# A change to a kernel

A Trainium2 kernel in raw Bass. Each change is traced through the code before it is run; then its result is given, and at the end why.

## The inputs

From the reference program:

~~~python
kernel_name = 'mk_flamingo_gated_d1_seqx_r4_231fa4'
~~~

The reference program's inputs, by name, type and shape:

~~~text
x: float32 [8, 512, 256]
ctx_1024: float32 [8, 512, 256]
g_xattn: float32 [1]
g_ffn: float32 [1]
L0_xattn_Wq: float32 [256, 256]
L0_xattn_Wkv: float32 [256, 512]
L0_xattn_Wout: float32 [256, 256]
L0_xattn_bout: float32 [256]
L0_ffn_w_red: float32 [256, 16]
L0_ffn_wg: float32 [8, 16]
L0_ffn_w1: float32 [8, 256, 1024]
L0_ffn_b1: float32 [8, 1024]
L0_ffn_w2: float32 [8, 1024, 256]
L0_ffn_b2: float32 [8, 256]
~~~

## The kernel

This version passes the check below. Parts that the changes do not touch are left out, as marked.

~~~python
from contextlib import ExitStack
import concourse.bass as bass
from concourse import mybir
F32 = mybir.dt.float32
BF16 = mybir.dt.bfloat16
I32 = mybir.dt.int32
U32 = mybir.dt.uint32
ALU = mybir.AluOpType
ACT = mybir.ActivationFunctionType
AX = mybir.AxisListType
P = 128
B, T, D = 8, 512, 256
TM = 512
KEYS = TM + T
HEADS, DH = 16, 16
QUADS = 4
HQ = HEADS // QUADS
CH = 8
PK = 16 * 2 * HQ
NB = T // P
KB = KEYS // P
KC = D // P
HALVES = 2
COLS = T + KEYS
# ... lines 25 to 31 left out
E, FF, GD = 8, 1024, 16
FC = FF // P
TOK = B * T
WIDE = KC * 2 * FF
# ... lines 36 to 40 left out
FIRST_TABLE = 18
TILES = 39
U = 4
NOTOK = 1 << 20
# ... lines 45 to 50 stand in the diff
        self.sem, self.base, self.n = sem, base, 0
    def add(self, ins, k=1):
        ins.then_inc(self.sem, k)
        self.n += k
        return ins
    def wait(self, eng):
        eng.wait_ge(self.sem, self.base + self.n)
class Ring:
    def __init__(self, depth, before, names):
        self.depth, self.before = depth, before
# ... lines 61 to 65 left out
    def bank(self, kind, *name):
        return self.at[kind][name] % self.depth
    def count(self, b, kind, *name):
        return self.start(b, kind[0]) + self.at[kind][name] + 1
# ... lines 70 to 76 left out
def peel(count, body):
    for p in range(count):
        body(p)
def wait(eng, sem, value):
    if not isinstance(value, int) or value > 0:
        eng.wait_ge(sem, value)
# ... lines 83 to 85 left out
def row_products(pe, c, ar, ps, q, h, i):
    nk = TM + (i + 1) * P
    mine = ar.qs[q][0:SROWS, h, i * P:(i + 1) * P]
    pe.matmul(ps[:, 0:TM], mine, ar.ks[q][0:SROWS, h, 0:TM], start=True, stop=True)
    pe.matmul(ps[:, TM:nk], mine, ar.ks[q][0:SROWS, h, TM:nk], start=True, stop=False)
    return pe.matmul(ps[:, nk - P:nk], c["identb"][:], c["mask_q"][:], start=False, stop=True)
def row_maximum(dve, c, ps, q, h, i):
    return dve.tensor_reduce(c[f"nm{q % 2}"][:, i, h:h + 1], ps[:, 0:TM + (i + 1) * P], AX.X, ALU.max, negate=True)
class Arena:
    def __init__(self, s, nc, c):
        NQ, NK, NV = HQ * T, HQ * KEYS, KB * HQ * 32 * 2
# ... lines 97 to 119 left out
def project(nc, c, ar, x, ctx, wq, wkv, parts_d, v_d, before):
    with ExitStack() as s:
        def sb(name, shape, dt):
            return s.enter_context(nc.sbuf_tensor(name, shape, dt))
        def sem(name):
            return s.enter_context(nc.semaphore(name))
# ... lines 126 to 142 left out
        w_in = sem("w_in")
        x_in = [sem(f"x_in{p}") for p in range(2)]
        stat_done, mean_done, var_done, rstd_done, norm_done = (
            sem(n) for n in ("stat_done", "mean_done", "var_done", "rstd_done", "norm_done"))
        tr_done, tr_out = sem("tr_done"), sem("tr_out")
        qk_done, first_out, rest_out, second_out, third_out = (
            sem(n) for n in ("qk_done", "first_out", "rest_out", "second_out", "third_out"))
        v_done, v_out = sem("v_done"), sem("v_out")
        ones_set = sem("ones_set")
        passed_pool, passed_dve = sem("passed_pool1"), sem("passed_dve1")
        part_st, v_st = ar.part_st, ar.v_st
        early_done, early_read = sem("early_done"), sem("early_read")
# ... lines 155 to 170 left out
        def load(sp, b, p):
# ... lines 172 to 181 left out
        with nc.Block() as block:
# ... lines 183 to 276 left out
            def _(act):
                def columns(b, p, t):
                    act.wait_ge(tr_done, 4 * b + t + 1)
                    half, k = t // 2, t % 2
                    act.activation(xcT[p][:, k, half * 512:(half + 1) * 512], psT[t % 2], ACT.Copy).then_inc(tr_out, 1)
# ... lines 282 to 288 left out
                def second(i, p, u):
                    b, hf, k = 2 * i + p, u // 3, ORDER[u % 3]
                    act.wait_ge(rest_out, UN * b + u + 1)
                    act.activation(part[p][hf][:, 1, k * 512:(k + 1) * 512], rest[u % 2][:], ACT.Copy).then_inc(second_out, 1)
# ... lines 293 to 318 left out
            def _(pe):
                def columns(i, p, t):
# ... lines 321 to 325 left out
                    wait(pe, tr_out, 4 * b + t - 1)
# ... lines 327 to 330 left out
                def body(i, p, last):
                    b = 2 * i + p
                    after = (i + p, 1 - p)
                    pe.wait_ge(tr_out, 4 * b + 2)
                    for u in range(UN):
                        hf, k = u // 3, ORDER[u % 3]
                        if u == 1:
                            pe.wait_ge(tr_out, 4 * b + 4)
                        wait(pe, rest_out, UN * b + u - 2)
                        for kc in range(KC):
                            w = wq_s[:, kc, hf * P:(hf + 1) * P] if k == 0 else wkv_s[:, kc, hf * P:(hf + 1) * P]
                            cols = slice(TM, KEYS) if k == 0 else slice((k - 1) * 512, k * 512)
                            ins = pe.matmul(psQ[u % 3], w, xcT[p][:, kc, cols], start=kc == 0, stop=kc == KC - 1)
# ... lines 344 to 350 left out
                    for t in range(4):
                        wait(pe, v_out, 4 * b + t - 1)
                        for n in range(2):
                            for kc in range(KC):
                                ins = pe.matmul(psV[t % 2][:, n, :], xcT[p][:, kc, (2 * t + n) * P:(2 * t + n + 1) * P],
                                                wkv_s[:, kc, D:2 * D], start=kc == 0, stop=kc == KC - 1)
# ... lines 357 to 371 left out
class Tail:
    def __init__(self, s, nc):
        def sb(name, shape, dt):
            return s.enter_context(nc.sbuf_tensor(name, shape, dt))
        def sem(name):
            return s.enter_context(nc.semaphore(name))
        self.raw = [sb(f"raw{p}", [P, T], F32) for p in range(2)]
        self.pk = [sb(f"pk{k}", [P, T], F32) for k in range(KC)]
        self.ot = [sb(f"ot{k}", [P, T], F32) for k in range(KC)]
        self.lc = sb("lc", [P, T // CH], F32)
        self.li = sb("li", [P, T // CH], F32)
        self.xres = sb("xres", [P, NB, D], F32)
        self.row = sb("row", [P, NB, ROW], F32)
        self.st = sb("st2", [P, NB, 6], F32)
        self.mv = sb("mv2", [P, NB, 2], F32)
# ... lines 387 to 393 stand in the diff
        self.ex = sb("ex", [P, NB, E], F32)
        self.esum = sb("esum", [P, NB], F32)
        self.einv = sb("einv", [P, NB], F32)
# ... lines 397 to 400 left out
        self.cumr = sb("cumr", [P, NB, E], F32)
# ... lines 402 to 416 left out
        self.tr = sb("tr", [1, FULL], F32)
        self.tr2 = sb("tr2", [1, FULL], F32)
        self.pk_in = [sem(f"pk_in{p}") for p in range(2)]
        (self.o_out, self.l_inv, self.r_in, self.ot_done, self.xb_done, self.l_in, self.l_st, self.x_in, self.chain, self.ve_done,
         self.rstd_done, self.ex_done, self.hn_done, self.idx_ready, self.row_out, self.step, self.pad_set, self.pad_ready,
         self.pad_out, self.dummy_out, self.table_done, self.passed_pool, self.passed_dve) = (
            sem(n) for n in ("o_out", "l_inv", "r_in", "ot_done", "xb_done", "l_in", "l_st", "xres_in", "chain", "ve_done",
                             "rstd2_done", "ex_done", "hn2_done", "idx_ready", "row_out", "step2", "pad_set", "pad_ready",
                             "pad_out", "dummy_out", "table_done", "passed_pool4", "passed_dve4"))
class Pieces:
    def __init__(self, bank, done, read, count, reused):
        self.bank, self.done, self.read, self.count, self.reused = bank, done, read, count, reused
# ... lines 429 to 441 left out
def spread(sp, tl, inv_d, tb, k):
    sp.wait_ge(tl.l_st, 16 * (tb + 1))
    for h in range(P // DH):
        o = P // DH * k + h
        sp.dma_start(tl.hT[DH * h:DH * (h + 1), k, :], inv_d[o:o + 1, :].to_broadcast([DH, T])).then_inc(tl.r_in, 16)
# ... lines 447 to 452 left out
def divide(pool, c, tl, tb):
    pool.wait_ge(tl.x_in, 16 * (tb + 1))
    pool.tensor_tensor(tl.xres[:], tl.xres[:], c["boutb"][:].unsqueeze(1).to_broadcast([P, NB, D]), ALU.add).then_inc(tl.xb_done, 1)
    pool.wait_ge(tl.r_in, 16 * (P // DH) * KC * (tb + 1))
    for k in range(KC):
        pool.tensor_tensor(tl.ot[k][:], tl.pk[k][:], tl.hT[:, k, :], ALU.mult).then_inc(tl.ot_done, 1)
def scatter(pool, tl, rows_d, tb):
    pool.wait_ge(tl.idx_ready, tb + 1)
    pool.sem_inc(tl.passed_pool, 1)
    for n in range(NB):
        pool.indirect_dma_start(rows_d[:, :], bass.IndirectOffsetOnAxis(ap=tl.slots[n][:, 0:1], axis=0),
                                tl.row[:, n, :], None).then_inc(tl.row_out, 16)
# ... lines 465 to 467 left out
def tail_vector(dve, c, tl, tb, p):
    k = Count(tl.chain, N_T * tb)
    row, lg, lmax, cand, cmin, oh = tl.row, tl.lg, tl.lmax, tl.cand, tl.cmin, tl.oh
    bc = lambda a: a.unsqueeze(2).to_broadcast([P, NB, E])
    bank = lambda j: p.bank(j)[:, 0:NB * E].rearrange("p (n e) -> p n e", e=E)
# ... lines 473 to 487 stand in the diff
    def mean():
        k.wait(dve)
        dve.sem_inc(tl.passed_dve, 1)
# ... lines 491 to 494 left out
    def scalars():
        dve.wait_ge(tl.rstd_done, tb + 1)
        k.wait(dve)
        dve.tensor_copy(row[:, :, D:D + 1], tl.rs[:].unsqueeze(2))
# ... lines 499 to 507 stand in the diff
        k.add(dve.tensor_tensor(tl.dif[:], lg[:], bc(lmax[:]), ALU.subtract))
        assert k.n == C_DIF
        k.add(dve.tensor_tensor(tl.eq[:], lg[:], bc(lmax[:]), ALU.is_equal))
    def candidates():
        k.wait(dve)
        k.add(dve.scalar_tensor_tensor(cand[:], tl.eq[:], -float(E), c["eiota"][:], ALU.mult, ALU.add))
    def least():
        k.wait(dve)
        k.add(dve.tensor_reduce(cmin[:], cand[:], AX.X, ALU.min))
    def one_hot():
# ... lines 518 to 520 left out
    def total():
        dve.wait_ge(tl.ex_done, tb + 1)
        k.add(dve.tensor_reduce(tl.esum[:], tl.ex[:], AX.X, ALU.add))
    def inverse():
        k.wait(dve)
        k.add(dve.reciprocal(tl.einv[:], tl.esum[:]))
    def score():
# ... lines 528 to 538 stand in the diff
        k.add(dve.tensor_reduce(tl.slot[:], tl.pick[:], AX.X, ALU.add))
    def slot_ints():
        k.wait(dve)
        for n in range(NB):
            ins = dve.tensor_copy(tl.slots[n][:], tl.slot[:, n:n + 1])
# ... lines 544 to 570 stand in the diff
        pe.matmul(ps[:, 0:NB * E], c["before"][:], o, start=True, stop=False, skip_group_check=True)
        for m in range(1, NB):
            pe.matmul(ps[:, m * E:NB * E], c["onesb"][:], o[:, 0:(NB - m) * E], start=False, stop=False,
                      skip_group_check=True)
        for m in range(NB):
            ins = pe.matmul(ps[:, NB * E:NB * E + E], c["onesb"][:], o[:, m * E:(m + 1) * E], start=False,
                            stop=m == NB - 1, skip_group_check=True)
# ... lines 578 to 587 stand in the diff
    for n in (2 * half, 2 * half + 1):
        ins = act.activation(tl.xres[:, n, :], tl.row[:, n, 0:D], ACT.Identity, bias=tl.row[:, n, D + 1:D + 2],
                             scale=tl.row[:, n, D:D + 1])
    ins.then_inc(tl.hn_done, 1)
# ... lines 592 to 594 left out
def tile_table(dve, c, tl, k, second):
    n, lo = (TILES - FULL, FULL) if second else (FULL, 0)
    ge, gs = (a[:, 0:n * E].rearrange("p (t e) -> p t e", e=E) for a in (tl.ge, tl.gs))
    te, tr, tr2, tf = tl.te[:, 0:n], tl.tr[:, 0:n], tl.tr2[:, 0:n], c["tf"][:, 0:n]
    took, over = tl.took[:, 0:E], tl.took[:, 1:E + 1]
    def whole():
        k.add(dve.tensor_tensor(tl.cf[:], c["run"][0:1, :], c["base"][0:1, :], ALU.subtract))
# ... lines 602 to 631 left out
    def reached():
        k.wait(dve)
        k.add(dve.tensor_tensor(ge, tf.unsqueeze(2).to_broadcast([1, n, E]),
                                tl.end[:].unsqueeze(1).to_broadcast([1, n, E]), ALU.is_ge))
        k.wait(dve)
        k.add(dve.tensor_reduce(te, ge, AX.X, ALU.add))
        k.add(dve.tensor_tensor(gs, ge, tl.skip[:].unsqueeze(1).to_broadcast([1, n, E]), ALU.mult))
# ... lines 639 to 656 left out
class Feed:
    def __init__(self, s, nc, c, rows_d, w1s_d):
# ... lines 659 to 661 left out
        self.row = [c["W1"][:, lo + 2 * ROW * r:lo + 2 * ROW * (r + 1)].bitcast(F32) for r in range(U)]
        self.row_in = [s.enter_context(nc.semaphore(f"row_in{r}")) for r in range(U)]
        self.own_in = [s.enter_context(nc.semaphore(f"own_in{p}")) for p in range(2)]
    def load_row(self, sp, t, r):
        first_row = sp.value_load(self.c["tile_r"][0:1, bass.ds(t, 1)], min_val=0, max_val=DUMMY)
        sp.dma_start(self.row[r], self.rows_d[bass.ds(first_row, P), :]).then_inc(self.row_in[r], 16)
# ... lines 668 to 671 left out
def attend(nc, c, ar, tl, feed, x, w1, b1, w2, parts_d, v_d, w1s_d, sums_d, inv_d, rows_d):
    N_M = 2
    PRO = 6 * HQ - EARLY
    with ExitStack() as s:
        def sb(name, shape, dt):
            return s.enter_context(nc.sbuf_tensor(name, shape, dt))
        def sem(name):
            return s.enter_context(nc.semaphore(name))
        qs, ks, vq, stk_in, v_in = ar.qs, ar.ks, ar.vq, ar.stk_in, ar.v_in
        pr = [c[f"wide{p}"][:].rearrange("p (h n) -> p h n", h=HQ) for p in range(2)]
        raw, xres = tl.raw, tl.xres
        stage = [sb(f"stage{p}", [P, FF], F32) for p in range(2)]
        w1p = [c["W2"][:, ((E - 1) * KC + k) * 2 * FF:((E - 1) * KC + k + 1) * 2 * FF].rearrange("p (s n) -> p s n", s=2)
               for k in range(KC)]
        nm = [c[f"nm{p}"] for p in range(2)]
        mp = sb("mp", [P, NB, 2, HQ], BF16)
        mT = [sb(f"mT{p}", [MROWS, T], BF16) for p in range(2)]
        b1n = raw[1][0:E * FC, 0:P]
        psA = [s.enter_context(nc.psum_tensor(f"psA{p}", [P, KEYS], F32)) for p in range(2)]
        psS = [s.enter_context(nc.psum_tensor(f"psS{p}", [P, 512], F32)) for p in range(3)]
        psO = s.enter_context(nc.psum_tensor("psO", [P, 512], F32))
        stage_in = [sem(f"stage_in{p}") for p in range(2)]
        w_hi, w_lo = sem("w_hi"), sem("w_lo")
        w1_st = [sem(f"w1_st{k}") for k in range(KC)]
        bias_in = sem("bias_in")
        row_done, row_read = sem("row_done"), sem("row_read")
        col_done, col_read = sem("col_done"), sem("col_read")
        pv_done, cleared = sem("pv_done"), sem("cleared")
        shift_made, shift_in = sem("shift_made"), sem("shift_in")
        passed_sp, passed_pool, passed_dve = sem("passed_sp2"), sem("passed_pool2"), sem("passed_dve2")
# ... lines 702 to 707 left out
        def width(bank):
            kb, q0, at = bank[-1]
            return at + T - q0
        def ahead(q, u, last):
            d = 1 if u < 8 else 2
            if last and q + d >= QUADS:
# ... lines 714 to 721 stand in the diff
                if ahead(q, u, last):
                    yield "max", q, u
                if not first and (q, u) in TAIL_ROW:
                    yield "tail", TAIL_ROW[q, u]
        def col_names(first, last):
            for q, u in STEPS:
# ... lines 728 to 731 left out
                if not first and (q, u) in TAIL_COL:
                    yield "tail", TAIL_COL[q, u]
        rows_r = Ring(2, PRO, row_names)
# ... lines 735 to 744 stand in the diff
            body(0, True, False)
            with eng.Fori(1, B - 1) as b:
                body(b, False, False)
            body(B - 1, False, True)
        with nc.Block() as block:
            @block.sync
            def _(sp):
                def load_x(b):
                    sp.dma_start(xres[:], x[bass.ds(b, 1)].rearrange("a (n p) d -> p (a n) d", p=P)).then_inc(tl.x_in, 16)
                def send_shift(q, read):
                    sp.wait_ge(col_read, read)
                    src = mT[q % 2]
                    sp.dma_start(qs[q][SROWS:SROWS + MROWS, :, :],
                                 src[:].unsqueeze(1).to_broadcast([MROWS, HQ, T])).then_inc(shift_in, 16)
# ... lines 759 to 776 left out
                def body(b, first, last):
                    kind = (first, last)
                    for q in range(QUADS):
                        n = b * QUADS + q
                        bn, qn = (b, q + 3) if q == 0 else (b + 1, q - 1)
                        if q == 0 or not last:
                            wait(sp, col_done, cols_r.start(b, first) if q == 0 else cols_r.count(b, kind, "exp", q - 1, 15, 0))
# ... lines 784 to 786 left out
                        if q == 1 and not first:
                            sp.wait_ge(tl.ot_done, KC * b)
                        if not (first and q == 0):
                            repack(sp, tl, sums_d, n - 1, (q - 1) % QUADS)
                        if q == 0 and not first:
# ... lines 792 to 798 stand in the diff
                            store_w1(b, q - 1)
                        if not (last and q == QUADS - 1):
                            send_shift((q + 1) % QUADS, cols_r.count(b, kind, "shift", q))
                        if q == 0 and not first:
                            store_inverses(sp, tl, inv_d, b - 1)
                            for k in range(KC):
# ... lines 805 to 807 left out
                for k in range(KC):
# ... lines 809 to 816 left out
            def _(pool):
                def clear(b, kind, q, g):
                    for k, at in enumerate((0, 512) if g == 2 else (0, 2 * P)):
                        diagonal = pr[g % 2][:, :, at:at + P]
                        pool.wait_ge(col_read, cols_r.count(b, kind, "exp", q, 4 * g + 3, k if g == 2 else 0))
# ... lines 822 to 839 left out
                def body(b, first, last):
                    kind = (first, last)
                    for q in range(QUADS):
# ... lines 843 to 845 left out
                        elif q in (1, 2):
# ... lines 847 to 863 left out
            def _(dve):
                def maxima(filled, ps, q, h, i):
                    dve.wait_ge(row_done, filled)
                    row_maximum(dve, c, ps, q, h, i).then_inc(row_read, 1)
                def shift(q, n, read, taken):
                    dve.wait_ge(row_read, read)
                    wait(dve, col_done, taken)
# ... lines 871 to 875 left out
                dve.wait_ge(tl.pad_set, 1)
                dve.memset(tl.pad[:, D + 3:D + 4].bitcast(I32), NOTOK).then_inc(tl.pad_set, 1)
                for w in range(PRO):
# ... lines 879 to 886 stand in the diff
                    assert first or len(parts) == len(TAIL_DVE)
                    for q in range(QUADS):
                        for u in range(16):
                            if u == 8 and not (last and q == QUADS - 1):
                                if q > 0:
                                    taken = cols_r.count(b, kind, "shift", q - 1)
                                else:
                                    taken = 1 if first else cols_r.count(b - 1, (False, False), "shift", QUADS - 1)
                                shift(q + 1, b * QUADS + q + 1, rows_r.count(b, kind, "max", q, 7), taken)
                            a = ahead(q, u, last)
                            if a:
                                maxima(rows_r.count(b, kind, "max", q, u), psA[rows_r.bank(kind, "max", q, u)], q + a[0], a[1], a[2])
                            if (q, u) == (0, 12) and not first:
                                inverse_sums(dve, tl, b - 1)
                            if not first:
                                for part, place in zip(parts, TAIL_DVE):
# ... lines 903 to 909 stand in the diff
            @block.scalar
            def _(act):
                act.wait_ge(col_done, 1)
                act.activation(mT[0][:], psS[0][0:MROWS, :], ACT.Copy).then_inc(col_read, 1)
                act.wait_ge(col_done, 2)
                act.activation(c["b1T"][:], psS[1][:, 0:E * FC], ACT.Copy).then_inc(col_read, 1)
                def body(b, first, last):
                    kind = (first, last)
                    for q in range(QUADS):
                        n = b * QUADS + q
                        for g in range(4):
                            for h in range(HQ):
# ... lines 922 to 924 left out
                                for k, bank in enumerate(banks(g)):
                                    act.wait_ge(col_done, cols_r.count(b, kind, "exp", q, u, k))
                                    act.activation(pr[g % 2][:, h, 512 * k:512 * k + width(bank)],
                                                   psS[cols_r.bank(kind, "exp", q, u, k)][:, 0:width(bank)], ACT.Exp).then_inc(col_read, 1)
                                if u == 2 and not (first and q == 0):
# ... lines 930 to 932 left out
                                    act.activation(raw[(q - 1) % 2][:], psO[:], ACT.Copy).then_inc(tl.o_out, 1)
                                if u == SHIFT_AT and not (last and q == QUADS - 1):
                                    qq = (q + 1) % QUADS
                                    act.wait_ge(col_done, cols_r.count(b, kind, "shift", q))
                                    wait(act, shift_in, 16 * n)
                                    act.activation(mT[qq % 2][:], psS[cols_r.bank(kind, "shift", q)][0:MROWS, :], ACT.Copy).then_inc(col_read, 1)
                                if not first:
                                    if (q, u) in ((2, 6), (2, 7)):
                                        normal(act, tl, b - 1, u - 6)
                                    if (q, u) in TAIL_COL:
                                        tail_copy(act, tl, pieces(b, kind), TAIL_COL[q, u])
# ... lines 944 to 948 left out
                act.activation(raw[1][:], psO[:], ACT.Copy).then_inc(tl.o_out, 1)
            @block.tensor
            def _(pe):
                def row_scores(ps, reused, q, h, i):
                    wait(pe, row_read, reused)
                    row_products(pe, c, ar, ps, q, h, i).then_inc(row_done, 1)
                def shift_rows(n, ps, reused):
                    pe.wait_ge(shift_made, N_M * (n + 1))
                    wait(pe, col_read, reused)
                    for i in range(NB):
                        ins = pe.matmul(ps[0:MROWS, i * P:(i + 1) * P], mp[:, i].rearrange("p a h -> p (a h)"), c["identb"][:],
                                        start=True, stop=True)
                    ins.then_inc(col_done, 1)
                def key_scores(b, kind, q, u, k):
                    wait(pe, col_read, cols_r.reused(b, kind, "exp", q, u, k))
                    ps, h = psS[cols_r.bank(kind, "exp", q, u, k)], u % HQ
# ... lines 965 to 968 left out
                    ins.then_inc(col_done, 1)
                def values(n, exped, q, g, parts=(0, 1)):
                    pe.wait_ge(col_read, exped)
# ... lines 972 to 980 left out
                for w in range(PRO):
# ... lines 982 to 984 left out
                    row_scores(psA[w % 2], w - 1, q, h, i)
                    if EARLY + w == 19:
                        shift_rows(0, psS[0], 0)
                pe.wait_ge(bias_in, 16)
                pe.transpose(psS[1][:, 0:E * FC], b1n, c["ident"][0:E * FC, 0:E * FC]).then_inc(col_done, 1)
                def body(b, first, last):
                    kind = (first, last)
                    for q in range(QUADS):
                        n = b * QUADS + q
                        pe.wait_ge(shift_in, 16 * (n + 1))
                        for g in range(4):
                            for h in range(HQ):
# ... lines 997 to 1000 left out
                                if a:
# ... lines 1002 to 1005 left out
                                    row_scores(psA[rows_r.bank(kind, "max", q, u)], rows_r.reused(b, kind, "max", q, u), aq, ah, i)
                                if not first and (q, u) in TAIL_ROW:
                                    tail_tensor(pe, c, tl, b - 1, pieces(b, kind), TAIL_ROW[q, u])
                                if h == 1:
                                    if g == 0 and not (first and q == 0):
                                        if q > 0:
                                            exped = cols_r.count(b, kind, "exp", q - 1, 15, 0)
                                        else:
                                            exped = cols_r.start(b, False)
# ... lines 1015 to 1018 left out
                                if g > 0 and h in (1, 3):
                                    values(n, cols_r.count(b, kind, "exp", q, 4 * g - 1, 1), q, g - 1, (h // 2,))
                                if u == SHIFT_AT and not (last and q == QUADS - 1):
                                    shift_rows(n + 1, psS[cols_r.bank(kind, "shift", q)], cols_r.reused(b, kind, "shift", q))
                                if not first and (q, u) in TAIL_COL:
                                    tail_tensor(pe, c, tl, b - 1, pieces(b, kind), TAIL_COL[q, u])
                iterate(pe, body)
                values(B * QUADS - 1, cols_r.count(B - 1, END, "exp", QUADS - 1, 15, 0), QUADS - 1, 3)
def setup(nc, c, g_x, g_f, wout, bout, w_red, wg, first_loads, fill):
    with ExitStack() as s:
        def sb(name, shape, dt):
            return s.enter_context(nc.sbuf_tensor(name, shape, dt))
# ... lines 1031 to 1036 stand in the diff
        wn2 = sb("wn2", [E, 1], F32)
        wn3 = sb("wn3", [E, 1], F32)
        wgn = sb("wgn", [E, GD], F32)
        ints = sb("ints", [P, 64], I32)
        ints_t = sb("ints_t", [1, TILES], I32)
# ... lines 1042 to 1047 stand in the diff
            @block.sync
            def _(sp):
# ... lines 1050 to 1056 stand in the diff
                sp.wait_ge(wload, 32)
                sp.wait_ge(load, 64)
            @block.gpsimd
            def _(pool):
                pool.memset(c["ident"][:], 0.0).then_inc(built, 1)
                pool.memset(c["identb"][:], 0.0).then_inc(built, 1)
                pool.memset(c["mask_q"][:], 0.0).then_inc(built, 1)
                pool.memset(c["before"][:], 1.0).then_inc(built, 1)
                pool.memset(c["onesb"][:], 1.0)
                pool.memset(c["mhalf"][:], -0.5).then_inc(built, 1)
                pool.wait_ge(built, 5)
                for m in (c["ident"], c["identb"]):
                    pool.affine_select(out=m[:], in_=m[:], compare_op=ALU.not_equal, fill=1.0, base=0,
                                       pattern=[[-1, P]], channel_multiplier=1).then_inc(built, 1)
# ... lines 1071 to 1089 left out
            def _(dve):
# ... lines 1091 to 1094 left out
                dve.tensor_copy(c["run"][:], ints[:, 32:40])
                dve.tensor_copy(c["base"][:], ints[:, 32:40])
                dve.tensor_copy(c["tokf"][:], ints[:, 40:40 + NB])
                dve.wait_ge(load, 64)
# ... lines 1099 to 1106 left out
                dve.tensor_scalar(wgn[:], wg_s[:], wn[:, 0:1], None, ALU.mult).then_inc(scaled, 1)
                dve.wait_ge(tanh_done, 1)
                dve.tensor_copy(c["tgf"][:], tg[:, 1:2])
                dve.wait_ge(wload, 32)
                dve.tensor_scalar(c["boutb"][:], c["boutb"][:], tg[:, 0:1], None, ALU.mult)
# ... lines 1112 to 1137 stand in the diff
        def sem(name):
            return s.enter_context(nc.semaphore(name))
        W2, b1T = c["W2"], c["b1T"]
        own, row, row_in, own_in = feed.own, feed.row, feed.row_in, feed.own_in
# ... lines 1142 to 1145 left out
        hh = [sb(f"hh{p}", [P, KC, 2, P], BF16) for p in range(2)]
# ... lines 1147 to 1151 left out
        psE = s.enter_context(nc.psum_tensor("fE", [P, 512], F32))
        psH = [s.enter_context(nc.psum_tensor(f"fH{p}", [P, 4, P], F32)) for p in range(4)]
        psY = [s.enter_context(nc.psum_tensor(f"fY{p}", [P, 512], F32)) for p in range(2)]
        stored = [sem(f"stored{r}") for r in range(U)]
        bias_in = sem("b2_in")
        end_done, end_read = sem("end_done"), sem("end_read")
        (hn_done, tr_done, hi_out, lo_out, h_done, g_done, ghi_done, glo_done, y_done, y_sum, res_done, passed_pool) = (
            sem(n) for n in ("hn_done", "tr_done", "hi_out", "lo_out", "h_done", "g_done", "ghi_done", "glo_done",
                             "y_done", "y_sum", "res_done", "passed_pool3"))
        passed_sp = sem("passed_sp3")
        pieces = Pieces(lambda j: psE, lambda j: end_done, lambda j: end_read, lambda j: j + 1, lambda j: j)
# ... lines 1163 to 1177 left out
        with nc.Block() as block:
            @block.sync
            def _(sp):
# ... lines 1181 to 1190 left out
                def body(i, r):
# ... lines 1192 to 1201 left out
                    if isinstance(i, int):
                        if t == 2:
                            collect(sp, tl, sums_d, LAST)
                        if t == 3:
# ... lines 1206 to 1212 stand in the diff
                tiles(sp, body)
            @block.gpsimd
            def _(pool):
                def body(i, r):
# ... lines 1217 to 1220 left out
                    if isinstance(i, int):
                        t = U * i + r
                        if t == 2:
# ... lines 1224 to 1230 stand in the diff
                    pool.wait_ge(stored[r], 16 * ((TILES + U - 1 - r) // U))
            @block.scalar
            def _(act):
                def high(i, r):
                    act.wait_ge(tr_done, U * i + r + 1)
                    act.activation(hh[r % 2][:, :, 0, :], psT[:, 0:D].rearrange("p (k n) -> p k n", k=KC),
                                   ACT.Copy).then_inc(hi_out, 1)
# ... lines 1238 to 1242 left out
                                             bias=b1T[:, bass.ds(e * FC + f, 1)])
                    ins.then_inc(g_done, 1)
                def body(i, r):
# ... lines 1246 to 1254 stand in the diff
                    gelu(e, i, r, 0)
                    after = ahead(i, r, 1)
                    if after:
                        high(*after)
                    gelu(e, i, r, 1)
                    if isinstance(i, int):
                        if t == 10:
# ... lines 1262 to 1269 stand in the diff
            @block.vector
            def _(dve):
                def norm(i, r):
                    dve.wait_ge(row_in[r], 16 * (i + 1))
                    dve.tensor_scalar(hn[r % 2][:], row[r][:, 0:D], row[r][:, D:D + 1], row[r][:, D + 1:D + 2],
                                      ALU.mult, ALU.add).then_inc(hn_done, 1)
                def low(i, r):
                    dve.wait_ge(hi_out, U * i + r + 1)
                    dve.tensor_tensor(hh[r % 2][:, :, 1, :], psT[:, 0:D].rearrange("p (k n) -> p k n", k=KC),
# ... lines 1279 to 1286 left out
                def result(i, r):
# ... lines 1288 to 1296 left out
                    dve.wait_ge(y_sum, t + 1)
                    wait(dve, stored[r], 16 * i)
                    dve.tensor_copy(ids[r][:], row[r][:, D + 3:D + 4].bitcast(U32))
# ... lines 1300 to 1306 stand in the diff
                def body(i, r):
                    for k in at(VECTOR_START, i, r):
                        parts[k]()
# ... lines 1310 to 1314 left out
                    for k in at(VECTOR_MID, i, r):
# ... lines 1316 to 1321 left out
                    elif not isinstance(i, int) or i > 0:
                        result(i - 1, U - 1)
                    for k in at(VECTOR_END, i, r):
                        parts[k]()
                    if isinstance(i, int):
# ... lines 1327 to 1333 stand in the diff
                norm(0, 0)
                norm(0, 1)
                low(0, 0)
# ... lines 1337 to 1339 left out
            def _(pe):
                def rows_T(i, r):
                    pe.wait_ge(hn_done, U * i + r + 1)
                    for k in range(KC):
                        ins = pe.transpose(psT[:, k * P:(k + 1) * P], hn[r % 2][:, k * P:(k + 1) * P], c["ident"][:])
                    ins.then_inc(tr_done, 1)
                def hidden(r, j):
                    p = r % 2
                    for k in range(4):
                        f, n = 4 * j + k, 0
                        for kc in range(KC):
                            for a, b in ((0, 0), (0, 1), (1, 0)):
                                n += 1
                                ins = pe.matmul(psH[2 * p + j][:, k, :], own[p][:, kc, a, f * P:(f + 1) * P],
                                                hh[p][:, kc, b, :], start=n == 1, stop=n == 3 * KC)
# ... lines 1355 to 1365 left out
                def body(i, r):
# ... lines 1367 to 1373 left out
                    if isinstance(i, int) and t in PIECE_MID:
                        tail_tensor(pe, c, tl, LAST, pieces, PIECE_MID[t])
# ... lines 1376 to 1385 left out
                    if isinstance(i, int) and t in PIECE_END:
                        tail_tensor(pe, c, tl, LAST, pieces, PIECE_END[t])
# ... lines 1388 to 1391 left out
def build(nc, x, ctx_1024, g_xattn, g_ffn, wq, wkv, wout, bout, w_red, wg, w1, b1, w2, b2, out):
    parts_d = nc.dram_tensor("qk_parts", (B, HALVES, 3, P, COLS), BF16, kind="Internal").ap()
    v_d = nc.dram_tensor("v_quads", (B, P, QUADS * KB * HQ * 32), F32, kind="Internal").ap()
    w1s_d = nc.dram_tensor("w1_split", (E, P, KC, 2, FF), BF16, kind="Internal").ap()
    sums_d = nc.dram_tensor("sums", (HEADS, T), F32, kind="Internal").ap()
    inv_d = nc.dram_tensor("inv_sums", (HEADS, T), F32, kind="Internal").ap()
    rows_d = nc.dram_tensor("sorted_rows", (DUMMY + P, ROW), F32, kind="Internal").ap()
    with ExitStack() as s:
        c = {}
        for name, shape, dt in (("ident", [P, P], F32), ("identb", [P, P], BF16), ("mask_q", [P, P], BF16),
# ... lines 1402 to 1408 stand in the diff
        ar = Arena(s, nc, c)
        for p in range(2):
            c[f"nm{p}"] = s.enter_context(nc.sbuf_tensor(f"nm{p}", [P, NB, HQ], F32))
        c["sel"] = s.enter_context(nc.sbuf_tensor("sel", [P, HQ], BF16))
        project(nc, c, ar, x, ctx_1024, wq, wkv, parts_d, v_d,
                lambda first_loads, fill: setup(nc, c, g_xattn, g_ffn, wout, bout, w_red, wg, first_loads, fill))
# ... lines 1415 to 1417 left out
        tl = Tail(s, nc)
# ... lines 1419 to 1423 left out
def kernel(**inputs):
# ... lines 1425 to 1434 left out
    out = nc.dram_tensor("out_0_dram", (B, T, D), _mybir.dt.float32, kind="ExternalOutput").ap()
# ... lines 1436 to 1438 left out
~~~

## The check

Each version is built for the chip and then run in the instruction-level simulator with its race detector on. The run must end, and the outputs must be finite and agree with the reference within bounds. A version can fail by a data race, a semaphore race, a deadlock, NaN or inf, wrong values, a read of memory that it has not written, or a refusal by the build. The simulator fills memory that was never written with NaN and refuses most reads of bytes that still belong to an earlier tile.

## Change 1, to the kernel above

~~~diff
--- before.py
+++ after.py
@@ -45,6 +45,7 @@
 QUAD = HQ * T + HQ * KEYS + KB * HQ * 32 * 2
 N_T = 17
 C_MEAN, C_SCAL, C_DIF, C_OH = 4, 5, 7, 11
+X_PIECES, T_PIECES, LOGITS, RANKS = (0, 1, 2), (3, 4), 5, 6
 MASKED = -1e30
 class Count:
     def __init__(self, sem, base=0):
@@ -387,7 +388,6 @@
         self.ve = sb("ve2", [P, NB], F32)
         self.rs = sb("rs2", [P, NB], F32)
         self.hT = sb("hT", [P, KC, T], F32)
-        self.redT = sb("redT", [GD, T], F32)
         self.lg = sb("lg", [P, NB, E], F32)
         self.lmax = sb("lmax", [P, NB], F32)
         self.dif = sb("dif", [P, NB, E], F32)
@@ -473,15 +473,17 @@
     def x1(n):
         if n == 0:
             dve.wait_ge(tl.xb_done, tb + 1)
+        m = 2 if n == 2 else 1
         dve.wait_ge(p.done(n), p.count(n))
-        dve.tensor_tensor(row[:, n, 0:D], p.bank(n)[:, 0:D], tl.xres[:, n, :], ALU.add).then_inc(p.read(n), 1)
+        dve.tensor_tensor(row[:, n:n + m, 0:D], p.bank(n)[:, 0:m * D].rearrange("p (n d) -> p n d", d=D), tl.xres[:, n:n + m, :],
+                          ALU.add).then_inc(p.read(n), 1)
     def token():
-        dve.wait_ge(p.read(3), p.count(3))
+        dve.wait_ge(p.read(2), p.count(2))
         k.add(dve.tensor_copy(row[:, :, D + 3:D + 4].bitcast(I32), c["tokf"][:].unsqueeze(2)))
         k.wait(dve)
         k.add(dve.tensor_scalar(c["tokf"][:], c["tokf"][:], float(T), None, ALU.add))
     def stats(n):
-        dve.wait_ge(p.read(n), p.count(n))
+        dve.wait_ge(p.read(min(n, 2)), p.count(min(n, 2)))
         ins = dve.bn_stats(tl.st[:, n, :], row[:, n, 0:D])
         if n == NB - 1:
             k.add(ins)
@@ -499,9 +501,7 @@
         k.add(dve.scalar_tensor_tensor(row[:, :, D + 1:D + 2], tl.mv[:, :, 0:1], -1.0, tl.rs[:].unsqueeze(2), ALU.mult, ALU.mult))
         assert k.n == C_SCAL
     def logits():
-        dve.wait_ge(p.done(7), p.count(7))
-        dve.tensor_copy(lg[:], bank(7)).then_inc(p.read(7), 1)
-        dve.wait_ge(p.read(7), p.count(7))
+        dve.wait_ge(p.read(LOGITS), p.count(LOGITS))
         k.add(dve.tensor_reduce(lmax[:], lg[:], AX.X, ALU.max))
     def differ():
         k.wait(dve)
@@ -528,11 +528,11 @@
         k.wait(dve)
         k.add(dve.tensor_scalar(row[:, :, D + 2:D + 3], tl.einv[:].unsqueeze(2), c["tgf"][:, 0:1], None, ALU.mult))
     def ranks():
-        dve.wait_ge(p.done(8), p.count(8))
+        dve.wait_ge(p.done(RANKS), p.count(RANKS))
         run = c["run"]
-        k.add(dve.tensor_tensor(tl.cumr[:], bank(8), run[:].unsqueeze(1).to_broadcast([P, NB, E]), ALU.add))
-        k.wait(dve)
-        dve.tensor_tensor(run[:], run[:], p.bank(8)[:, NB * E:NB * E + E], ALU.add).then_inc(p.read(8), 1)
+        k.add(dve.tensor_tensor(tl.cumr[:], bank(RANKS), run[:].unsqueeze(1).to_broadcast([P, NB, E]), ALU.add))
+        k.wait(dve)
+        dve.tensor_tensor(run[:], run[:], p.bank(RANKS)[:, NB * E:NB * E + E], ALU.add).then_inc(p.read(RANKS), 1)
         k.add(dve.tensor_tensor(tl.pick[:], tl.cumr[:], oh[:], ALU.mult))
     def slot_sum():
         k.wait(dve)
@@ -544,27 +544,27 @@
         ins.then_inc(tl.idx_ready, 1)
         assert k.n == N_T, k.n
     return [lambda: x1(0), lambda: stats(0), lambda: x1(1), lambda: stats(1), lambda: x1(2), lambda: stats(2),
-            lambda: x1(3), token, lambda: stats(3), mean, scalars, logits, differ, candidates, least, one_hot, total, inverse,
+            token, lambda: stats(3), mean, scalars, logits, differ, candidates, least, one_hot, total, inverse,
             score, ranks, slot_sum, slot_ints]
 def tail_tensor(pe, c, tl, tb, p, j):
     wait(pe, p.read(j), p.reused(j))
     ps = p.bank(j)
-    if j < 4:
+    if j in X_PIECES:
         pe.wait_ge(tl.ot_done, KC * tb + KC)
-        for k in range(KC):
-            ins = pe.matmul(ps[:, 0:D], tl.ot[k][:, j * P:(j + 1) * P], c["wout"][:, k, :], start=k == 0, stop=k == KC - 1)
-    elif j < 6:
+        for m in range(2 if j == 2 else 1):
+            for k in range(KC):
+                ins = pe.matmul(ps[:, m * D:(m + 1) * D], tl.ot[k][:, (j + m) * P:(j + m + 1) * P], c["wout"][:, k, :],
+                                start=k == 0, stop=k == KC - 1)
+    elif j in T_PIECES:
         pe.wait_ge(tl.hn_done, 2 * tb + 2)
+        k = j - T_PIECES[0]
         for n in range(NB):
-            ins = pe.transpose(ps[:, n * P:(n + 1) * P], tl.xres[:, n, (j - 4) * P:(j - 3) * P], c["ident"][:])
-    elif j == 6:
-        pe.wait_ge(p.read(5), p.count(5))
-        for k in range(KC):
-            ins = pe.matmul(ps[0:GD, :], c["wred"][:, k, :], tl.hT[:, k, :], start=k == 0, stop=k == KC - 1)
-    elif j == 7:
-        pe.wait_ge(p.read(6), p.count(6))
+            ins = pe.transpose(ps[:, n * P:(n + 1) * P], tl.xres[:, n, k * P:(k + 1) * P], c["ident"][:])
+    elif j == LOGITS:
+        pe.wait_ge(p.read(T_PIECES[1]), p.count(T_PIECES[1]))
         for n in range(NB):
-            ins = pe.matmul(ps[:, n * E:(n + 1) * E], tl.redT[:, n * P:(n + 1) * P], c["wgT"][:], start=True, stop=True)
+            for k in range(KC):
+                ins = pe.matmul(ps[:, n * E:(n + 1) * E], tl.hT[:, k, n * P:(n + 1) * P], c["wrg"][:, k, :], start=k == 0, stop=k == KC - 1)
     else:
         pe.wait_ge(tl.chain, N_T * tb + C_OH)
         o = tl.oh[:].rearrange("p n e -> p (n e)")
@@ -578,10 +578,10 @@
     ins.then_inc(p.done(j), 1)
 def tail_copy(act, tl, p, j):
     act.wait_ge(p.done(j), p.count(j))
-    if j < 6:
-        ins = act.activation(tl.hT[:, j - 4, :], p.bank(j)[:], ACT.Copy)
+    if j in T_PIECES:
+        ins = act.activation(tl.hT[:, j - T_PIECES[0], :], p.bank(j)[:], ACT.Copy)
     else:
-        ins = act.activation(tl.redT[:], p.bank(j)[0:GD, :], ACT.Copy)
+        ins = act.activation(tl.lg[:].rearrange("p n e -> p (n e)"), p.bank(j)[:, 0:NB * E], ACT.Copy)
     ins.then_inc(p.read(j), 1)
 def normal(act, tl, tb, half):
     act.wait_ge(tl.chain, N_T * tb + C_SCAL)
@@ -714,8 +714,8 @@
                 return None
             return d, (2 + u // 4) % HQ, u % 4
         SHIFT_AT = 11
-        TAIL_ROW = {(1, 10): 0, (1, 12): 1, (1, 14): 2, (2, 0): 3, (2, 14): 7, (3, 2): 8}
-        TAIL_COL = {(2, 8): 4, (2, 10): 5, (2, 12): 6}
+        TAIL_ROW = {(1, 10): 0, (1, 12): 1, (1, 14): 2, (3, 2): RANKS}
+        TAIL_COL = {(2, 8): T_PIECES[0], (2, 10): T_PIECES[1], (2, 12): LOGITS}
         STEPS = [(q, u) for q in range(QUADS) for u in range(16)]
         def row_names(first, last):
             for q, u in STEPS:
@@ -735,10 +735,11 @@
         cols_r = Ring(3, 2, col_names)
         END = (False, True)
         def pieces(b, kind):
-            ring = lambda j: cols_r if j in (4, 5, 6) else rows_r
-            return Pieces(lambda j: (psS if j in (4, 5, 6) else psA)[ring(j).bank(kind, "tail", j)],
-                          lambda j: col_done if j in (4, 5, 6) else row_done,
-                          lambda j: col_read if j in (4, 5, 6) else row_read,
+            in_cols = T_PIECES + (LOGITS,)
+            ring = lambda j: cols_r if j in in_cols else rows_r
+            return Pieces(lambda j: (psS if j in in_cols else psA)[ring(j).bank(kind, "tail", j)],
+                          lambda j: col_done if j in in_cols else row_done,
+                          lambda j: col_read if j in in_cols else row_read,
                           lambda j: ring(j).count(b, kind, "tail", j),
                           lambda j: ring(j).reused(b, kind, "tail", j))
         def iterate(eng, body):
@@ -792,7 +793,7 @@
                             collect(sp, tl, sums_d, b - 1)
                         if q == 3:
                             if not first:
-                                sp.wait_ge(col_done, cols_r.count(b, kind, "tail", 5))
+                                sp.wait_ge(col_done, cols_r.count(b, kind, "tail", T_PIECES[1]))
                             load_x(b)
                         load_weights(b, q)
                         if q in (1, 2):
@@ -879,8 +880,8 @@
                     maxima(w + 1, psA[w % 2], *place(EARLY + w))
                     if EARLY + w == 15:
                         shift(0, 0, w + 1, 0)
-                TAIL_DVE = ((1, 10), (1, 11), (1, 12), (1, 13), (1, 14), (1, 15), (2, 0), (2, 1), (2, 1), (2, 2), (2, 5), (2, 14),
-                            (2, 15), (2, 15), (3, 0), (3, 0), (3, 1), (3, 1), (3, 2), (3, 2), (3, 3), (3, 4))
+                TAIL_DVE = ((1, 10), (1, 11), (1, 12), (1, 13), (1, 14), (1, 15), (2, 1), (2, 1), (2, 2), (2, 5), (2, 13),
+                            (2, 14), (2, 14), (2, 15), (2, 15), (3, 1), (3, 1), (3, 2), (3, 2), (3, 3), (3, 4))
                 def body(b, first, last):
                     kind = (first, last)
                     parts = None if first else tail_vector(dve, c, tl, b - 1, pieces(b, kind))
@@ -903,7 +904,7 @@
                                     if place == (q, u):
                                         part()
                             if last and (q, u) == (3, 5):
-                                dve.wait_ge(row_read, rows_r.count(b, kind, "tail", 8))
+                                dve.wait_ge(row_read, rows_r.count(b, kind, "tail", RANKS))
                                 for part in tile_table(dve, c, tl, Count(tl.step), False):
                                     part()
                 iterate(dve, body)
@@ -1031,6 +1032,8 @@
         def sem(name):
             return s.enter_context(nc.semaphore(name))
         gates = sb("gates", [P, 2], F32)
+        wred = sb("wred", [P, KC, GD], F32)
+        both = sb("both", [GD, D + E], F32)
         wg_s = sb("wg_s", [E, GD], F32)
         wsq = sb("wsq", [E, GD], F32)
         wn = sb("wn", [E, 1], F32)
@@ -1042,6 +1045,7 @@
         tg = sb("tg", [P, 2], F32)
         ps = s.enter_context(nc.psum_tensor("ps_setup", [P, 512], F32))
         sel_set = sem("sel_set")
+        tr_out = sem("wg_tr_out")
         load, wload, built, ints_set, tanh_done, step, norm_done, scaled, tr = (
             sem(n) for n in ("g_load", "w_load", "built", "ints_set", "tanh_done", "step", "wg_norm", "scaled", "wg_tr"))
         with nc.Block() as block:
@@ -1050,7 +1054,7 @@
                 sp.dma_start(gates[:, 0:1], g_x.rearrange("(a n) -> a n", a=1).to_broadcast([P, 1])).then_inc(load, 16)
                 sp.dma_start(gates[:, 1:2], g_f.rearrange("(a n) -> a n", a=1).to_broadcast([P, 1])).then_inc(load, 16)
                 sp.dma_start(wg_s[:], wg).then_inc(load, 16)
-                sp.dma_start(c["wred"][:], w_red.rearrange("(k p) n -> p k n", p=P)).then_inc(load, 16)
+                sp.dma_start(wred[:], w_red.rearrange("(k p) n -> p k n", p=P)).then_inc(load, 16)
                 sp.dma_start(c["wout"][:], wout.rearrange("(k p) n -> p k n", p=P)).then_inc(wload, 16)
                 sp.dma_start(c["boutb"][:], bout.rearrange("(a n) -> a n", a=1).to_broadcast([P, D])).then_inc(wload, 16)
                 first_loads(sp)
@@ -1112,26 +1116,35 @@
                 dve.tensor_scalar(c["wout"][:].rearrange("p q n -> p (q n)"), c["wout"][:].rearrange("p q n -> p (q n)"),
                                   tg[:, 0:1], None, ALU.mult)
                 dve.wait_ge(tr, 1)
-                dve.tensor_copy(c["wgT"][:], ps[0:GD, 0:E])
+                dve.tensor_copy(both[:], ps[0:GD, 0:D + E]).then_inc(tr_out, 1)
+                dve.wait_ge(tr, 2)
+                dve.tensor_copy(c["wrg"][:].rearrange("p k e -> p (k e)"), ps[:, 0:KC * E])
             @block.scalar
             def _(act):
                 act.wait_ge(load, 64)
                 act.activation(tg[:], gates[:], ACT.Tanh).then_inc(tanh_done, 1)
             @block.tensor
             def _(pe):
+                pe.wait_ge(load, 64)
+                pe.wait_ge(built, 7)
+                for k in range(KC):
+                    pe.transpose(ps[0:GD, k * P:(k + 1) * P], wred[:, k, :], c["ident"][:])
                 pe.wait_ge(scaled, 1)
-                pe.wait_ge(built, 7)
-                pe.transpose(ps[0:GD, 0:E], wgn[:], c["ident"][0:E, 0:E]).then_inc(tr, 1)
+                pe.transpose(ps[0:GD, D:D + E], wgn[:], c["ident"][0:E, 0:E]).then_inc(tr, 1)
+                pe.wait_ge(tr_out, 1)
+                for k in range(KC):
+                    ins = pe.matmul(ps[:, k * E:(k + 1) * E], both[:, k * P:(k + 1) * P], both[:, D:D + E], start=True, stop=True)
+                ins.then_inc(tr, 1)
 def experts(nc, c, tl, feed, b2, sums_d, inv_d, rows_d, out):
     out_d = out.rearrange("b t d -> (b t) d")
     LAST = B - 1
     SPREAD_AT = {4: 0, 5: 1}
-    PIECE_MID = {6: 0, 7: 2, 11: 4, 13: 7, 14: 8}
-    PIECE_END = {6: 1, 7: 3, 11: 5, 12: 6}
-    VECTOR_START = {7: (2,), 8: (6,)}
-    VECTOR_MID = {6: (0,), 7: (4,), 8: (7, 8), 13: (11, 12, 13), 14: (16, 17, 18, 19)}
-    VECTOR_END = {6: (1,), 7: (3, 5), 8: (9,), 9: (10,), 13: (14, 15), 14: (20, 21)}
-    TABLE_AT = {15: (0, 1), 16: (2, 3)}
+    PIECE_MID = {6: 0, 7: 2, 11: T_PIECES[0], 12: LOGITS, 13: RANKS}
+    PIECE_END = {6: 1, 11: T_PIECES[1]}
+    VECTOR_START = {7: (2,)}
+    VECTOR_MID = {6: (0,), 7: (4,), 8: (7,), 12: (10, 11, 12), 13: (15, 16, 17, 18)}
+    VECTOR_END = {6: (1,), 7: (3, 5, 6), 8: (8,), 9: (9,), 12: (13, 14), 13: (19, 20)}
+    TABLE_AT = {14: (0, 1), 15: (2, 3)}
     with ExitStack() as s:
         def sb(name, shape, dt):
             return s.enter_context(nc.sbuf_tensor(name, shape, dt))
@@ -1206,7 +1219,7 @@
                             store_inverses(sp, tl, inv_d, LAST)
                         if t in SPREAD_AT:
                             spread(sp, tl, inv_d, LAST, SPREAD_AT[t])
-                        if t == 17:
+                        if t == 16:
                             send_pads()
                 sp.dma_start(b2b, b2.rearrange("(a e) d -> a (e d)", a=1).to_broadcast([P, E * D])).then_inc(bias_in, 16)
                 repack(sp, tl, sums_d, B * QUADS - 1, QUADS - 1)
@@ -1224,7 +1237,7 @@
                             divide(pool, c, tl, LAST)
                         if t == 7:
                             rstd(pool, c, tl, LAST)
-                        if t == 13:
+                        if t == 12:
                             scatter(pool, tl, rows_d, LAST)
                 tiles(pool, body)
                 for r in range(U):
@@ -1246,9 +1259,7 @@
                     t = U * i + r
                     if isinstance(i, int):
                         if t == 12:
-                            tail_copy(act, tl, pieces, 5)
-                        if t == 13:
-                            tail_copy(act, tl, pieces, 6)
+                            tail_copy(act, tl, pieces, T_PIECES[1])
                         if t == FULL:
                             act.wait_ge(tl.table_done, 6)
                     e = expert_of(act, t)
@@ -1262,8 +1273,9 @@
                             normal(act, tl, LAST, 0)
                             normal(act, tl, LAST, 1)
                         if t == 11:
-                            tail_copy(act, tl, pieces, 4)
-                        if t == 13:
+                            tail_copy(act, tl, pieces, T_PIECES[0])
+                        if t == 12:
+                            tail_copy(act, tl, pieces, LOGITS)
                             gates(act, tl, LAST)
                 high(0, 0)
                 tiles(act, body)
@@ -1300,7 +1312,7 @@
                     dve.scalar_tensor_tensor(res[r], y[:], row[r][:, D + 2:D + 3], row[r][:, 0:D],
                                              ALU.mult, ALU.add).then_inc(res_done, 1)
                 def pad_rows():
-                    dve.wait_ge(end_read, 9)
+                    dve.wait_ge(end_read, RANKS + 1)
                     dve.tensor_copy(tl.padi[:], c["run"][0:1, :]).then_inc(tl.pad_ready, 1)
                 parts = tail_vector(dve, c, tl, LAST, pieces)
                 table = tile_table(dve, c, tl, Count(tl.step, FIRST_TABLE), True)
@@ -1327,7 +1339,7 @@
                         t = U * i + r
                         if t == 1:
                             inverse_sums(dve, tl, LAST)
-                        if t == 14:
+                        if t == 13:
                             pad_rows()
                     for k in at(TABLE_AT, i, r):
                         table[k]()
@@ -1402,7 +1414,7 @@
                                 ("before", [P, P], BF16), ("onesb", [P, P], BF16),
                                 ("mhalf", [P, NB], F32), ("half", [P, 1], F32), ("eiota", [P, NB, E], F32),
                                 ("run", [P, E], F32), ("base", [P, E], F32), ("tokf", [P, NB], F32),
-                                ("wred", [P, KC, GD], F32), ("wout", [P, KC, D], F32), ("boutb", [P, D], F32), ("wgT", [GD, E], F32),
+                                ("wrg", [P, KC, E], F32), ("wout", [P, KC, D], F32), ("boutb", [P, D], F32),
                                 ("tgf", [P, 1], F32), ("tf", [1, TILES], F32), ("b1T", [P, E * FC], F32), ("tile_e", [1, TILES], I32), ("tile_w", [1, TILES], I32), ("tile_r", [1, TILES], I32)):
             c[name] = s.enter_context(nc.sbuf_tensor(name, shape, dt))
         c["W1"] = s.enter_context(nc.sbuf_tensor("W1", [P, E * KC * 2 * FF], BF16))
~~~

### Trace

1. Hunks in order.
 - Constants: X_PIECES (0,1,2), T_PIECES (3,4), LOGITS 5, RANKS 6.
 - Tail: `redT` goes.
 - `x1`: piece 2 adds rows 2 and 3 together. `token` and `stats` wait on piece 2.
 - `logits`: the DVE copy into `lg` goes, replaced by a wait on read(LOGITS).
 - `ranks`: bank 8 becomes RANKS. The parts list drops to 21.
 - `tail_tensor`: piece 2 fills 512 columns; LOGITS multiplies `hT` by `wrg`.
 - `tail_copy`: ACT writes `lg`.
 - attend: TAIL_ROW, TAIL_COL, `pieces`, the SP wait before `load_x`, TAIL_DVE, and the table wait.
 - setup: local `wred`, `both`, semaphore `tr_out`; two transposes and two matmuls in `ps`; `wrg` produced.
 - experts: schedule tables, `send_pads`, `scatter`, ACT copies, `pad_rows` each moved.
 - build: `wrg` replaces `wred` and `wgT`.

2. Setup: is `wrg` the right product, and ordered? PE waits `load` 64 (four DMAs of 16) and `built` 7 (five memsets, then the selects of `ident` and `identb`). It transposes [128,16] twice into ps[0:16, 0:256] and [8,16] into ps[0:16, 256:264]. That is 264 fp32, inside one 2 KiB bank. Only the last transpose increments `tr`; the Trainium skill's TensorE page has MATMULs complete in program order and a transpose is a MATMUL, so `tr` 1 covers all three. DVE copies `both` and raises `tr_out`. PE overwrites ps[:, 0:16] only after `pe.wait_ge(tr_out, 1)`. Out[p,e] is the sum over g of wred[kP+p,g]·wgn[e,g], with K=16 on both operands. DVE copies it after `tr` 2. The algebra equals the removed two matmuls, up to fp32 rounding.

3. Piece 2 in PSUM. Group m=0 writes columns 0:256 with k=0,1 and finishes; m=1 then starts on 256:512 of the same bank. Does the second `start` spoil the first sum? The PSUM page says `first_mm` clears bits and not data, and the first group is already complete, so nothing is lost. `psE` is [P,512] and psA[p] has 1024 columns; both fit. The same holds for LOGITS, whose two k steps per n finish before the next n.

4. The DVE add at n=2: `row[:, 2:4, 0:D]`, the bank viewed [P,2,256], `xres[:, 2:4, :]`. Shapes agree, and only one input is in PSUM. For n=0,1 the shape is [P,1,256]. Row 3 is now written at (1,14) instead of (2,0). The printed wait ahead of every row write is `xb_done` in x1(0), so row 3 stands under the same wait as rows 0 to 2, already written before (2,0).

5. Chain numbers. token adds 2, stats(3) adds 1, mean brings 4, scalars 5, the lmax reduce 6, dif 7. The removed copy used `p.read`, not `k`, so C_DIF and N_T still hold.

6. Row ring, depth 2. A middle trip had 64 maxima and six tails (70 names); now four tails make 68, again even, so static bank numbers stay valid through the Fori. DVE order: TAIL_DVE has 11+10=21 places for 21 parts. x1(0),(1),(2) fall at (1,10),(1,12),(1,14) and ranks at (3,2), exactly where PE issues them after the step's maximum. `row_read` therefore increments in ring order.

7. Column ring. Tails remain at (2,8),(2,10),(2,12), three as before. PE at (2,12) waits read(T_PIECES[1]), which ACT raises at (2,10); the earlier ACT copy of piece 3 precedes it. DVE `logits` at (2,13) waits the ACT copy at (2,12). Is there a cycle? ACT `normal` needs scalars at (2,5), and PE's rows through (2,12) need DVE reads of earlier steps only. None of the printed waits reaches DVE beyond (2,13).

8. Reuse of `lg`: can ACT overwrite it while DVE still reads the previous batch? Before the (2,12) copy ACT passed `normal`, `act.wait_ge(tl.chain, N_T * tb + C_SCAL)`. That count lies past all 17 increments of batch tb-1, including `dif` and `eq`. The old readers are finished.

9. Reuse of `hT`: PE LOGITS reads it, and next batch's spread DMAs overwrite it. DVE `logits` waits for the ACT copy that waited for this matmul; later in DVE order comes `inverse_sums`, whose result `store_inverses` sends before spread's `l_st` wait. The body of `store_inverses` is left out; the path through DVE is preserved where the old piece 7 wait gave it. For `xres`, SP waits T_PIECES[1], the last transpose that reads it.

10. Experts, pieces 0 to 6 on one bank, reused(j)=j. PE order: t=6: 0,1; t=7: 2; t=11: 3,4; t=12: 5; t=13: 6. Increments: DVE three, ACT three, DVE one, each gated by the next piece's wait, so `end_read` values are unambiguous. `pad_rows` waits 7, the final count. Parts: 6:0,1; 7:2,4,3,5,6; 8:7,8; 9:9; 12:10–14; 13:15–20; every part is run once. stats(1) after x1(2) only meets a wait of 2 at 3.

11. t=12 is the tightest place. ACT copies T1 at its start, freeing PE's LOGITS at PE mid. ACT then runs `gelu` twice and `high`, copies LOGITS at its end and enters `gates`. DVE mid 12 sits in part 10 until that copy, then part 11 gives C_DIF to `gates`. Could a `gelu` of tile 12 need DVE work after mid 12? The prologue `norm(0, 0)`, `norm(0, 1)`, `low(0, 0)` indicates tile inputs are prepared a body ahead, so `low` of 12 and `norm` of 13 precede it. The waits inside `gelu` are left out. No cycle follows from printed lines.

12. t=13: total waits `ex_done` from ACT at 12's end; RANKS waits C_OH from part 14 at DVE end 12; ranks waits PE mid 13. Pool `scatter` at 12 waits for slot_ints at DVE end 13, the one-tile lead it had before (13 against 14). `pad_rows` at 13 precedes table parts at 14 and 15; the ACT table wait remains at `FULL`. `send_pads` moves one tile with `pad_rows`.

13. Space. Tail loses 2 KiB per partition and the constants shrink by 96 bytes. Setup gains 128+1056 bytes; its total cannot be formed from what is printed, but growth is small.

14. Weighing. No fault is established. The riskiest new access is ACT's write of `lg`, closed by the C_SCAL wait in `normal` and read(LOGITS) on DVE. Residual doubt lies in the new DVE-on-ACT wait at tile 12 and in a routing tie flipped by fused rounding. The forecast is a pass.

Verdict before the run: it passes the check (chance of passing: 83 in 100).

### Result

The version passed the check. It also gave the right result on a Trainium2 chip.

## Why change 1 passed

A near version failed with a data race:

~~~text
PsumBankConflict: PSUM bank conflict (core 0): PE WRITE(ps_setup) and the earlier DVE READ(ps_setup) both use PSUM bank 7, partitions 0-31, and nothing orders them: the earlier instruction is DVE instruction #15 and engine PE is only synchronized with DVE instructions through #11.
Prior Instruction I-127 : DVE TensorCopy wait:S[wg_tr]>=1 out=[dt.float32@wredT_set:[[256, 16], [1, 256]]] in=[dt.float32@ps_setup_set:[[512, 16], [1, 256]]]  update:S[wg_tr_out]++1
[cut]
~~~

From that version to this one:

~~~diff
--- before.py
+++ after.py
@@ -1034,6 +1034,5 @@
         gates = sb("gates", [P, 2], F32)
         wred = sb("wred", [P, KC, GD], F32)
-        wredT = sb("wredT", [GD, D], F32)
-        wgT = sb("wgT", [GD, E], F32)
+        both = sb("both", [GD, D + E], F32)
         wg_s = sb("wg_s", [E, GD], F32)
         wsq = sb("wsq", [E, GD], F32)
@@ -1118,8 +1117,6 @@
                                   tg[:, 0:1], None, ALU.mult)
                 dve.wait_ge(tr, 1)
-                dve.tensor_copy(wredT[:], ps[0:GD, 0:D]).then_inc(tr_out, 1)
+                dve.tensor_copy(both[:], ps[0:GD, 0:D + E]).then_inc(tr_out, 1)
                 dve.wait_ge(tr, 2)
-                dve.tensor_copy(wgT[:], ps[0:GD, D:D + E]).then_inc(tr_out, 1)
-                dve.wait_ge(tr, 3)
                 dve.tensor_copy(c["wrg"][:].rearrange("p k e -> p (k e)"), ps[:, 0:KC * E])
             @block.scalar
@@ -1132,11 +1129,10 @@
                 pe.wait_ge(built, 7)
                 for k in range(KC):
-                    ins = pe.transpose(ps[0:GD, k * P:(k + 1) * P], wred[:, k, :], c["ident"][:])
-                ins.then_inc(tr, 1)
+                    pe.transpose(ps[0:GD, k * P:(k + 1) * P], wred[:, k, :], c["ident"][:])
                 pe.wait_ge(scaled, 1)
                 pe.transpose(ps[0:GD, D:D + E], wgn[:], c["ident"][0:E, 0:E]).then_inc(tr, 1)
-                pe.wait_ge(tr_out, 2)
+                pe.wait_ge(tr_out, 1)
                 for k in range(KC):
-                    ins = pe.matmul(ps[:, k * E:(k + 1) * E], wredT[:, k * P:(k + 1) * P], wgT[:], start=True, stop=True)
+                    ins = pe.matmul(ps[:, k * E:(k + 1) * E], both[:, k * P:(k + 1) * P], both[:, D:D + E], start=True, stop=True)
                 ins.then_inc(tr, 1)
 def experts(nc, c, tl, feed, b2, sums_d, inv_d, rows_d, out):
~~~

The riskiest place is the one PSUM bank `ps_setup` that setup uses for both transposes and products. The PSUM page's rule decides it: two engines may not touch the same bank and 32-partition quadrant at once, even in disjoint columns. The message applies the same rule to bank 7, partitions 0-31.

In the near version the `wred` transposes raised `tr` to 1, and DVE then read `ps[0:GD, 0:D]`. PE meanwhile waited only on `scaled` before transposing `wgn` into `ps[0:GD, D:D + E]`. `scaled` comes from an earlier DVE instruction, so it says nothing about that read. This fits "only synchronized with DVE instructions through #11" against the read at #15. The message does not print the PE write's columns, but only the `wgn` transpose is left: the `wred` transposes precede `tr` 1, and the products wait for `tr_out` 2, which follows the read.

Here only the last transpose carries `.then_inc(tr, 1)`, and PE completes in program order, so `dve.wait_ge(tr, 1)` keeps DVE off the bank until all three are done. One copy, `both[:], ps[0:GD, 0:D + E]`, takes everything out. `pe.wait_ge(tr_out, 1)` holds the matmuls until that copy ends, and `dve.wait_ge(tr, 2)` holds the last read until they finish. The near version on the chip: not run. This version ran correctly there.

The trace in hindsight. Step 2 decided it: "Only the last transpose increments `tr`", with `tr_out` before the overwrite and `tr` 2 before the last read. It spoke of ordering and overwriting and did not name the bank rule for disjoint columns, and step 14 ranked `lg` as riskier.

The recounts hold: 264 columns, 21 parts, 70 names falling to 68, 96 bytes net, 128+1056 bytes. Step 1 is loose on `stats`: by `min(n, 2)` only `stats(2)` and `stats(3)` wait on piece 2.

Step 4's reuse of `row`, step 9's `store_inverses` and step 11's `gelu` waits rested on left-out lines. The pass settles the two doubts of step 14 for this input: tile 12 did not deadlock, and the rounding stayed within the bounds.

To carry over. When a change puts several PE results into one PSUM bank, check that no PE write to that bank and quadrant can run while another engine reads an earlier result, even from other columns. Signal after the last write, and make the next write wait for the read.
